# A change to a kernel

A Trainium2 kernel in raw Bass. Each change is traced through the code before it is run; then its result is given, and at the end why.

## The inputs

From the reference program:

~~~python
kernel_name = 'mk_perceiver_d2_seqx_r8_5a59be'
~~~

The reference program's inputs, by name, type and shape:

~~~text
x: float32 [16, 64, 256]
ctx_512: float32 [16, 1601, 64]
L0_xattn_Wq: float32 [2048, 256]
L0_xattn_w_kc_q: float32 [16, 128, 192]
L0_xattn_w_kc_kv: float32 [16, 128, 64]
L0_xattn_W_qr: float32 [16, 192, 64]
L0_xattn_W_kr: float32 [16, 64, 64]
L0_xattn_Wo: float32 [256, 2048]
L0_attn_W_q: float32 [256, 256]
L0_attn_W_k: float32 [256, 256]
L0_attn_W_v: float32 [256, 256]
L0_attn_W_o: float32 [256, 256]
L0_ffn_gate_w: float32 [16, 256]
L0_ffn_w_gate: float32 [16, 256, 176]
L0_ffn_w_up: float32 [16, 256, 176]
L0_ffn_w_down: float32 [16, 176, 256]
L0_ffn_sw_gate: float32 [256, 352]
L0_ffn_sw_up: float32 [256, 352]
L0_ffn_sw_down: float32 [352, 256]
L1_xattn_Wq: float32 [256, 256]
L1_xattn_Wkv_expand: float32 [512, 64]
L1_xattn_Wout: float32 [256, 256]
L1_attn_ln_w: float32 [256]
L1_attn_ln_b: float32 [256]
L1_attn_Wk: float32 [256, 256]
L1_attn_Wv: float32 [256, 256]
L1_attn_Wr: float32 [256, 256]
L1_attn_Wo: float32 [256, 256]
L1_attn_mix_k: float32 [256]
L1_attn_mix_v: float32 [256]
L1_attn_mix_r: float32 [256]
L1_attn_time_decay: float32 [256]
L1_attn_current_token_weight: float32 [256]
L1_ffn_gate_w: float32 [64, 256]
L1_ffn_gu_w: float32 [64, 128, 256]
L1_ffn_dp_w: float32 [64, 256, 64]
L1_ffn_sh_gate_w: float32 [64, 256]
L1_ffn_sh_up_w: float32 [64, 256]
L1_ffn_sh_down_w: float32 [256, 64]
L1_ffn_sh_gate1_w: float32 [1, 256]
~~~

## The kernel

This version passes the check below. Parts that the changes do not touch are left out, as marked.

~~~python
from contextlib import ExitStack
import concourse.bass as bass
from concourse import mybir
F32 = mybir.dt.float32
F32R = mybir.dt.float32r
BF16 = mybir.dt.bfloat16
ALU = mybir.AluOpType
ACT = mybir.ActivationFunctionType
AX = mybir.AxisListType
P = 128
BATCH, SEQ, HID = 16, 64, 256
TOK = BATCH * SEQ
TILES = TOK // P
HC = HID // P
BLK = 512
EPS = 1e-5
NEG = -1.0e30
HEADS = 16
KEYS, DC, DCQ, RR, DK = 1601, 64, 192, 64, 128
KT = -(-KEYS // P)
# ... lines 21 to 26 left out
DH = HID // HEADS
# ... lines 28 to 39 left out
    def link(ins):
        n[0] += 1
        ins.then_inc(sem, 1)
        eng.wait_ge(sem, n[0])
    return link
def layernorm(nc, sems, name, X, ident, outs, affine=None, s_affine=None, twice=False, loads=None, x_load=None):
    with ExitStack() as ctx:
        sb = lambda n, s, d=F32: ctx.enter_context(nc.sbuf_tensor(f"{name}_{n}", s, d))
        sem = lambda n: sems(f"{name}_{n}")
# ... lines 49 to 55 left out
        with nc.Block() as block:
# ... lines 57 to 61 left out
            def _(dve):
# ... lines 63 to 93 left out
                for g in range(4):
                    c, half = g % 2, g // 2
                    cols = slice(half * BLK, half * BLK + BLK)
                    if len(outs) == 2:
                        dve.wait_ge(s_hi, g + 1)
                        dve.tensor_tensor(outs[1][:, c, cols], psT[g][:, :], outs[0][:, c, cols].bitcast(F32),
                                          ALU.subtract).then_inc(s_lo, 1)
                    elif g % 2:
                        dve.wait_ge(s_tr, g + 1)
                        if affine is None:
                            dve.tensor_copy(outs[0][:, c, cols], psT[g][:, :]).then_inc(s_lo, 1)
                        else:
                            w, b = affine
                            dve.tensor_scalar(outs[0][:, c, cols], psT[g][:, :], w[:, c:c + 1], b[:, c:c + 1],
                                              ALU.mult, ALU.add).then_inc(s_lo, 1)
# ... lines 109 to 119 left out
            def _(act):
# ... lines 121 to 125 left out
                for g in range(4):
                    c, half = g % 2, g // 2
                    cols = slice(half * BLK, half * BLK + BLK)
                    if len(outs) == 2:
                        act.wait_ge(s_tr, g + 1)
                        act.activation(outs[0][:, c, cols], psT[g][:, :], ACT.Copy).then_inc(s_hi, 1)
                    elif g % 2 == 0:
                        act.wait_ge(s_tr, g + 1)
                        if affine is None:
                            act.activation(outs[0][:, c, cols], psT[g][:, :], ACT.Copy).then_inc(s_hi, 1)
                        else:
                            w, b = affine
                            act.activation(outs[0][:, c, cols], psT[g][:, :], ACT.Identity,
                                           scale=w[:, c:c + 1], bias=b[:, c:c + 1]).then_inc(s_hi, 1)
def load_latents(sp, src, raw, s_raw, b):
    sp.dma_start(raw[:, 0:KT - 1, :],
# ... lines 142 to 164 stand in the diff
    sb = lambda n, s: ctx.enter_context(nc.sbuf_tensor("lw_" + n, s, F32))
    return {
        "wqrT": sb("wqr", [RR, HEADS, DCQ]),
        "wkrT": sb("wkr", [RR, HEADS, DC]),
        "wkcqT": sb("wkcq", [DCQ // 2, 2, HEADS, DK]),
        "wq": sb("wq", [DK, HEADS, HID]),
        "wkckv": sb("wkv", [DK, HEADS, DC]),
        "woT": sb("wo", [DK, HEADS, HID]),
    }
def latent_weights(nc, sems, ident, M, V, w, s_w, src, raw, s_raw, rope, s_rope):
    with ExitStack() as ctx:
        sb = lambda n, s, d=F32: ctx.enter_context(nc.sbuf_tensor("lw_" + n, s, d))
        sem = lambda n: sems("lw_" + n)
        CC = DCQ // 2
        PAIRS = HEADS // 2
        wqr, wkr, wkcq, wq, wkv, wo = (w[n] for n in ("wqrT", "wkrT", "wkcqT", "wq", "wkckv", "woT"))
# ... lines 181 to 186 left out
        s_t1, s_t1s, s_t2T, s_t2Ts, s_t2, s_t2s, s_mT, s_mTs, s_m, s_ms, s_v, s_vs = (
            sem(n) for n in ("t1", "t1s", "t2T", "t2Ts", "t2", "t2s", "mT", "mTs", "m", "ms", "v", "vs"))
# ... lines 189 to 280 left out
def latent_attention(nc, sems, X, xnT, ident, M, V, src, raw, s_raw, KV, rope, s_rope):
    with ExitStack() as ctx:
        sb = lambda n, s, d=F32: ctx.enter_context(nc.sbuf_tensor("la_" + n, s, d))
        sem = lambda n: sems("la_" + n)
        ps = lambda n, w: ctx.enter_context(nc.psum_tensor("la_" + n, [P, w], F32))
# ... lines 286 to 298 left out
        psS = [ps(f"psS{i}", BLK) for i in range(2)]
# ... lines 300 to 326 left out
        def rows(kt):
# ... lines 328 to 372 left out
        def exponents(pe, u, qt, kt):
            first = isinstance(u, int) and u == 0
            bb, m = qt // 2 % 2, rows(kt)
# ... lines 376 to 411 left out
        with nc.Block() as block:
# ... lines 413 to 449 left out
            def _(pe):
# ... lines 451 to 463 left out
                def step(i, qt, last):
# ... lines 465 to 474 left out
                    for n, (kind, slot, g) in enumerate(rounds_of(qt, last)):
                        bank = (psM, psE[2])[n]
# ... lines 477 to 499 left out
            def _(act):
                def misc(number, kind, slot, g, source):
# ... lines 502 to 509 left out
                    else:
                        for b in range(2):
                            for half in range(2):
                                view, bank = q_views(slot, g, half, b, source)
# ... lines 514 to 521 left out
                def exps(u, qt, kt):
                    later = not (isinstance(u, int) and u < 2)
                    if kt == 0 and later:
                        act.wait_ge(s_pv, u - 1)
                        act.wait_ge(s_part, u - 1)
                    act.wait_ge(s_tp, KT * u + kt + 1)
                    act.activation(weights_of(qt, kt), psE[kt % 3][0:rows(kt), :], ACT.Exp).then_inc(s_ex, 1)
# ... lines 529 to 552 left out
            def _(dve):
# ... lines 554 to 560 left out
                def misc(number, kind, slot, g, source):
# ... lines 562 to 569 left out
                    else:
                        for b in range(2):
                            for half in range(2):
                                view, bank = q_views(slot, g, half, b, source)
# ... lines 574 to 576 left out
                def maxima(u, c0, c1):
# ... lines 578 to 588 left out
                    dve.tensor_reduce(mt[:, :, 64:65], nm[:, :, :], AX.X, ALU.max, negate=True).then_inc(s_m, 1)
                def quotient(u, qt, b, halves=(0, 1)):
                    for half in halves:
                        q, h = slice(half * P, half * P + P), 4 * (qt % 2) + 2 * half
                        if half == 0:
                            dve.wait_ge(s_pv, u + 1)
                            dve.wait_ge(s_sm, u + 1)
                        dve.reciprocal(rsum[:, q], psV[qt % 2][:, QP + half * P:QP + half * P + P]).then_inc(s_rs, 1)
                        dve.wait_ge(s_rs, 2 * u + half + 1)
                        dve.tensor_tensor(ctx_all[:, h:h + 2, bass.ds(b, 1), :].rearrange("p j b s -> p j (b s)"),
                                          psV[qt % 2][:, q].rearrange("p (j s) -> p j s", j=2),
                                          rsum[:, q].rearrange("p (j s) -> p j s", j=2), ALU.mult).then_inc(s_ctx, 1)
# ... lines 601 to 606 left out
                    misc(2 + g, "Q", 0, g, BANKS0[2 + g])
                maxima(1, 0, 4)
                def turn(i, last):
                    for qt in range(QB):
                        u = i * QB + qt
                        if not (last and qt == QB - 1):
                            maxima(u + 1, 4, 16)
# ... lines 614 to 623 stand in the diff
                            misc(R0 + 2 * u + 1, *todo[1], psE[2])
                        if ahead:
                            maxima(u + 2, 2, 4)
                        if done:
                            quotient(*done, (1,))
                turn(0, False)
                with dve.Fori(1, TURNS - 1) as i:
                    turn(i, False)
                turn(TURNS - 1, True)
                quotient(QUADS - 1, QB - 1, BATCH - 1)
        s_o, s_x = sem("o"), sem("x")
        psO = [psS[0], psM]
        with nc.Block() as block:
            @block.tensor
            def _(pe):
                for t in range(TILES):
# ... lines 640 to 645 left out
                    last.then_inc(s_o, 1)
            @block.vector
            def _(dve):
                for t in range(TILES):
                    dve.wait_ge(s_o, t + 1)
                    dve.tensor_tensor(X[:, t, :], X[:, t, :], psO[t % 2][:, 0:HID], ALU.add).then_inc(s_x, 1)
def head_attention(nc, sems, name, X, qin, ident, wq, s_w, mask_value, keys, values, out_w):
    shared = values is None
    with ExitStack() as ctx:
        sb = lambda n, s, d=F32: ctx.enter_context(nc.sbuf_tensor(f"{name}_{n}", s, d))
        sem = lambda n: sems(f"{name}_{n}")
        ps = lambda n: ctx.enter_context(nc.psum_tensor(f"{name}_{n}", [P, BLK], F32))
        HPC = HEADS // HC
        PAIRS = HEADS // 2
        scale = 1.0 / float(DH) ** 0.5
        wk, kin, wv = keys
# ... lines 662 to 669 stand in the diff
        E = [sb(f"E{i}", [P, HEADS, SEQ]) for i in range(2)]
        mx, sm, rs = (sb(n, [P, HEADS]) for n in ("mx", "sm", "rs"))
        if shared:
            v = sb("v", [P, TILES, HID])
            pbar = sb("pbar", [P, 2, SEQ])
# ... lines 675 to 681 stand in the diff
        oT = sb("oT", [P, HC, P])
        psP = [ps("psP0"), ps("psP1")]
        psS = [[ps(f"psS{i}{c}") for c in range(HC)] for i in range(2)]
        psT = [ps("psT0"), ps("psT1")]
# ... lines 686 to 693 stand in the diff
            @block.gpsimd
            def _(pool):
                link = chain(pool, s_pool)
                link(pool.memset(headmask[:, :], 1.0))
                link(pool.memset(causal[:, :, :], 0.0))
                if shared:
                    link(pool.memset(blockmask[:, :], 0.0))
# ... lines 701 to 730 stand in the diff
                def bank():
                    if n >= 2:
                        pe.wait_ge(s_pe, n - 1)
# ... lines 734 to 740 stand in the diff
                            ics = range(HC) if kk == P else range(1)
                            for ic in ics:
                                m = rhs[:, ic, blk * BLK:(blk + 1) * BLK] if kk == P else rhs[:, blk * BLK:(blk + 1) * BLK]
                                l = w[:, ic, oc * P:(oc + 1) * P] if kk == P else w[:, oc * P:(oc + 1) * P]
# ... lines 745 to 762 stand in the diff
                        last = pe.matmul(psP[1][:, 0:HID], qin[:, ic, g * P:(g + 1) * P], wv[:, ic, :],
                                         start=(ic == 0), stop=(ic == HC - 1))
                    last.then_inc(s_p, 1)
                def tail(k, T):
                    if k == 1 and shared:
                        pe.wait_ge(s_a, T + 1)
                        if T:
                            pe.wait_ge(s_ae, T)
# ... lines 771 to 777 stand in the diff
                            for j in range(4):
                                last = pe.transpose(psT[g][:, j * P:(j + 1) * P],
                                                    E[T % 2][:, 8 * g + 2 * j:8 * g + 2 * j + 2, :].rearrange(
                                                        "p h k -> p (h k)"), ident[:, :])
                            last.then_inc(s_b, 1)
                    elif k == 2 and shared:
                        pe.wait_ge(s_pe, n + T + 1)
                        pe.wait_ge(s_ae, T + 1)
                        if T:
                            pe.wait_ge(s_oe, T)
                        for c in range(HC):
                            last = pe.matmul(psT[1][:, c * P:(c + 1) * P], v[:, T, c * P:(c + 1) * P], pbT[:, :],
                                             start=True, stop=True)
                        last.then_inc(s_o, 1)
                    elif k == 2:
# ... lines 793 to 803 stand in the diff
                        pe.wait_ge(s_o, T + 1)
                        if T:
                            pe.wait_ge(s_oe, T)
                        if T >= 2:
                            pe.wait_ge(s_fe, T - 1)
                        for c in range(HC):
                            last = pe.transpose(psP[1][:, c * P:(c + 1) * P], Os[:, c * P:(c + 1) * P], ident[:, :])
                        last.then_inc(s_D2, 1)
                    elif k == 4 and not shared:
                        pe.wait_ge(s_oe, T + 1)
                        if T:
                            pe.wait_ge(s_fe, T)
                        for c in range(HC):
                            last = pe.matmul(psP[1][:, HID:2 * HID], oT[:, c, :], out_w[:, c, :],
                                             start=(c == 0), stop=(c == HC - 1))
                        last.then_inc(s_f, 1)
                    elif k == 3 and shared:
                        pe.wait_ge(s_oe, T + 1)
                        if T:
                            pe.wait_ge(s_fe, T)
                        for c in range(HC):
                            last = pe.matmul(psP[0][:, 0:HID], oT[:, c, :], out_w[:, c, :],
# ... lines 826 to 847 stand in the diff
                            tail(k, T)
                    if step + 1 < TILES:
                        scores(step + 1)
                    if shared and step < TILES:
                        values(step)
                    for k, T in reversed(steps(step)):
                        if k in (1, 2):
                            tail(k, T)
# ... lines 856 to 890 stand in the diff
                        elif k == 1 and not shared:
                            if T:
                                act.wait_ge(s_be, T)
                            for g in range(2):
                                act.wait_ge(s_b, 2 * T + g + 1)
                                act.activation(AT[:, 4 * g:4 * g + 4, :].rearrange("p j q -> p (j q)"), psT[g][:, :],
                                               ACT.Copy).then_inc(s_ae, 1)
                        elif k == 2 and shared:
                            act.wait_ge(s_o, T + 1)
                            if T:
# ... lines 901 to 946 stand in the diff
                            dve.tensor_tensor(X[:, T, :], X[:, T, :], o, ALU.add).then_inc(s_fe, 1)
                    for k, T in steps(step):
                        if k == 1 and shared:
# ... lines 950 to 964 stand in the diff
                                dve.wait_ge(s_En, T)
                            dve.reciprocal(rs[:, :], sm[:, :]).then_inc(s_rs, 1)
                    for k, T in steps(step):
                        if k == 1 and shared:
                            dve.wait_ge(s_b, T + 1)
                            if T:
                                dve.wait_ge(s_o, T)
                            dve.tensor_tensor(pbT[:, :], psT[0][:, 0:P], blockmask[:, :], ALU.mult).then_inc(s_ae, 1)
def experts(nc, sems, name, X, ident, stream, router, cdram, E, K, NT, gated, out=None, s_out=None):
    with ExitStack() as ctx:
        sb = lambda n, s, d=F32: ctx.enter_context(nc.sbuf_tensor(f"{name}_{n}", s, d))
        sem = lambda n: sems(f"{name}_{n}")
        ps = lambda n: ctx.enter_context(nc.psum_tensor(f"{name}_{n}", [P, BLK], F32))
# ... lines 978 to 1027 left out
        H = TILES // 2
# ... lines 1029 to 1036 left out
        with nc.Block() as block:
# ... lines 1038 to 1099 left out
            def _(pe):
# ... lines 1101 to 1139 left out
                def gate_or_up(o, slot, k, tok, signal):
                    for c in range(HC):
                        cols = slice((2 * k + c) * P, (2 * k + c + 1) * P)
# ... lines 1143 to 1145 left out
                def down(r_done, slot, blk, first, final):
                    cols = [slice(4 * P + oc * P, 5 * P + oc * P) for oc in range(HC)]
# ... lines 1148 to 1387 left out
def time_mix(nc, sems, X, xT, w, cols, s_w):
    with ExitStack() as ctx:
        sb = lambda n, s, d=F32: ctx.enter_context(nc.sbuf_tensor("tm_" + n, s, d))
        sem = lambda n: sems("tm_" + n)
# ... lines 1392 to 1402 left out
        bank = [ctx.enter_context(nc.psum_tensor(f"tm_ps{i}", [P, BLK], F32)) for i in range(8)]
        (s_dch, s_ach, s_mix, s_pr, s_ev, s_pd, s_shift, s_dec, s_start, s_u, s_exp, s_kv, s_cv, s_B, s_rw, s_o, s_x, s_z) = (
            sem(n) for n in ("dch", "ach", "mix", "pr", "ev", "pd", "shift", "dec", "start", "u", "exp", "kv", "cv", "B",
                             "rw", "o", "x", "z"))
        starts = lambda x, c: x[:, c, :].rearrange("p (b t) -> p b t", t=SEQ)[:, :, 0:1]
        rest = lambda x, c: x[:, c, :].rearrange("p (b t) -> p b t", t=SEQ)[:, :, 1:SEQ]
        before = lambda x, c: x[:, c, :].rearrange("p (b t) -> p b t", t=SEQ)[:, :, 0:SEQ - 1]
        with nc.Block() as block:
# ... lines 1411 to 1476 left out
            def _(dve):
# ... lines 1478 to 1492 left out
                dve.tensor_scalar(shift[:, 3, :], cols["current_token_weight"], -1.0, None, ALU.mult).then_inc(s_shift, 1)
                mix(1)
                dve.wait_ge(s_z, 4)
                for c in range(HC):
# ... lines 1497 to 1499 left out
                    dve.tensor_tensor(rest(u, c), rest(k, c), before(norm, c), ALU.subtract).then_inc(s_u, 1)
                mix(2)
                for c in range(HC):
# ... lines 1503 to 1518 left out
                    dve.tensor_tensor(B[:, c, :], B[:, c, :], ec[:, c, :], ALU.add).then_inc(s_B, 1)
# ... lines 1520 to 1526 left out
                for T in range(TILES):
                    dve.wait_ge(s_o, T + 1)
                    dve.tensor_tensor(X[:, T, :], X[:, T, :], bank[T][:, 0:HID], ALU.add).then_inc(s_x, 1)
def perceiver(nc, src, out, cdram):
    with ExitStack() as top:
        sb = lambda n, s, d=F32: top.enter_context(nc.sbuf_tensor(n, s, d))
        sem = lambda n: nc.alloc_semaphore(n)
        sems = Semaphores(nc)
        X = sb("X", [P, TILES, HID])
        ident = sb("ident", [P, P])
        s_x = [sem(f"x_in{k}") for k in range(2)]
        s_const, s_out = sem("const"), sem("out")
        x_view = src["x"].rearrange("(t p) h -> p t h", p=P)
        with ExitStack() as ctx:
            s1 = lambda n, s, d=F32: ctx.enter_context(nc.sbuf_tensor(n, s, d))
# ... lines 1542 to 1553 stand in the diff
                with nc.Block() as block:
                    @block.gpsimd
                    def _(pool):
                        pool.memset(ident[:, :], 0.0).then_inc(s_const, 1)
                        pool.wait_ge(s_const, 1)
                        pool.affine_select(out=ident[:, :], in_=ident[:, :], compare_op=ALU.not_equal, fill=1.0,
                                           base=0, pattern=[[-1, P]], channel_multiplier=1)
                        pool.memset(raw[:, KT - 1, :], 0.0)
                        for t in KV:
                            pool.memset(t[:, KT, :], 0.0)
                    @block.sync
                    def _(sp):
                        for k in range(2):
                            sp.dma_start(X[:, 4 * k:4 * k + 4, :], x_view[:, 4 * k:4 * k + 4, :]).then_inc(s_x[k], 16)
# ... lines 1568 to 1579 stand in the diff
            sems.recycle()
        with ExitStack() as ctx:
            s2 = lambda n, s, d=F32: ctx.enter_context(nc.sbuf_tensor(n, s, d))
            xnT = s2("a0_xnT", [P, HC, TOK])
            w = {n: s2(n, [P, HC, HID]) for n in ("a0_wq", "a0_wk", "a0_wv", "a0_wo")}
            s_w = {n: sems("w_" + n) for n in w}
            def loads(sp):
                for n in w:
                    sp.dma_start(w[n][:], src[n]).then_inc(s_w[n], 16)
            layernorm(nc, sems, "ln1", X, ident, (xnT,), loads=loads)
            head_attention(nc, sems, "a0", X, xnT, ident, w["a0_wq"], list(s_w.values()), -1.0e9,
                           (w["a0_wk"], xnT, w["a0_wv"]), None, w["a0_wo"])
        with ExitStack() as ctx:
            experts(nc, sems, "f0", X, ident, src["f0_stream"], src["f0_router"], cdram[0], 16, 4, 25, False)
            sems.recycle()
        with ExitStack() as ctx:
# ... lines 1596 to 1600 left out
            s_w = {n: sems("w_" + n) for n in w}
            def loads(sp):
                for n in w:
                    sp.dma_start(w[n][:], src[n]).then_inc(s_w[n], 16)
            layernorm(nc, sems, "ln3", X, ident, (xnT,), loads=loads)
            head_attention(nc, sems, "x1", X, xnT, ident, w["x1_wq"], list(s_w.values()), NEG,
                           (w["x1_wk"], w["x1_lat"], w["x1_wv"]), "latent", w["x1_wo"])
        with ExitStack() as ctx:
            s5 = lambda n, s, d=F32: ctx.enter_context(nc.sbuf_tensor(n, s, d))
            xT = s5("tm_xT", [P, HC, TOK])
            w = [s5(f"tm_w{n}", [P, HC, HID]) for n in "kvro"]
            cols = s5("tm_cols", [P, 7, HC])
            names = ("ln_w", "ln_b", "mix_k", "mix_v", "mix_r", "time_decay", "current_token_weight")
            col = {n: cols[:, i, :] for i, n in enumerate(names)}
            s_w = [sems(f"tm_w{n}_in") for n in "kvro"]
            s_cols = sems("tm_cols_in")
            def loads(sp):
                sp.dma_start(cols[:], src["tm_cols"]).then_inc(s_cols, 16)
                for n, t, s in zip("kvro", w, s_w):
                    sp.dma_start(t[:], src["tm_w" + n]).then_inc(s, 16)
                sp.wait_ge(s_cols, 16)
            layernorm(nc, sems, "ln4", X, ident, (xT,), affine=(col["ln_w"], col["ln_b"]), s_affine=s_cols, twice=True,
                      loads=loads)
            time_mix(nc, sems, X, xT, w, col, s_w)
        with ExitStack() as ctx:
            experts(nc, sems, "f1", X, ident, src["f1_stream"], src["f1_router"], cdram[1], 64, 8, 33, True, out, s_out)
def rope_tables():
    import numpy as np
    f = np.float32
    inv = (f(1.0) / np.power(f(10000.0), (np.arange(0, DC, 2, dtype=f) / f(DC)).astype(f)).astype(f)).astype(f)
    angle = (np.arange(KEYS, dtype=f)[:, None] * inv[None, :]).astype(f).astype(np.float64)
    sin = np.repeat(np.sin(angle), 2, axis=-1)
    cos = np.repeat(np.cos(angle), 2, axis=-1)
    sin[:, :DC // 2] *= -1
    tiles = []
    for t in (cos, sin):
        full = np.zeros((KT * P, DC), f)
        full[:KEYS] = t
        tiles.append(np.ascontiguousarray(full.reshape(KT, P, DC).transpose(1, 0, 2)))
    return tiles
def kernel(**inputs):
    import numpy as np
    import concourse.bacc as bacc
    from concourse.bass_utils import run_bass_kernel_spmd
    a = {k: np.asarray(v) for k, v in inputs.items()}
    arrays = layouts(a)
    nc = bacc.Bacc("TRN2", target_bir_lowering=False, num_devices=1)
    arrays = {k: np.ascontiguousarray(v) for k, v in arrays.items()}
    src = {k: nc.dram_tensor("in_" + k, v.shape, mybir.dt.from_np(v.dtype), kind="ExternalInput").ap()
           for k, v in arrays.items()}
    out = nc.dram_tensor("out", (TOK, HID), F32, kind="ExternalOutput").ap()
    cdram = [nc.dram_tensor(n, (e, TOK), F32, kind="Internal").ap() for n, e in (("f0_combine", 17), ("f1_combine", 65))]
    perceiver(nc, src, out, cdram)
    r = run_bass_kernel_spmd(nc, [{"in_" + k: v for k, v in arrays.items()}], core_ids=[0])
# ... lines 1655 to 1662 stand in the diff
    d["wq"] = a["L0_xattn_Wq"].reshape(HEADS, DK, HID).transpose(1, 0, 2)
    d["wkckv"] = a["L0_xattn_w_kc_kv"].transpose(1, 0, 2)
    d["woT"] = a["L0_xattn_Wo"].reshape(HID, HEADS, DK).transpose(2, 1, 0)
    by_chunk = lambda w: w.reshape(HC, P, -1).transpose(1, 0, 2)
    for n, k in (("a0_wq", "W_q"), ("a0_wk", "W_k"), ("a0_wv", "W_v"), ("a0_wo", "W_o")):
        d[n] = by_chunk(a["L0_attn_" + k])
    d["x1_wq"] = by_chunk(a["L1_xattn_Wq"].T)
    d["x1_wo"] = by_chunk(a["L1_xattn_Wout"].T)
    d["x1_wk"], d["x1_wv"] = a["L1_xattn_Wkv_expand"][:HID].T, a["L1_xattn_Wkv_expand"][HID:].T
    d["x1_lat"] = a["ctx_512"][:, :SEQ].transpose(2, 0, 1).reshape(DC, TOK)
# ... lines 1673 to 1675 left out
    d["tm_cols"] = np.stack([a["L1_attn_" + n].reshape(HC, P).T for n in names], axis=1)
    def stream(gate, up, down, NT):
        f = np.float32
        s = np.zeros((NT, P, 6 * P), f)
        H = gate.shape[1]
        pad = lambda m, ax: np.pad(m, [(0, NT * P - H if i == ax else 0) for i in range(2)])
        for at, m in ((0, gate), (2 * P, up)):
# ... lines 1683 to 1685 left out
    E, I, NT = 16, 176, 25
# ... lines 1687 to 1691 left out
    E, I, NT = 64, 64, 33
# ... lines 1693 to 1701 left out
~~~

## The check

Each version is built for the chip and then run in the instruction-level simulator with its race detector on. The run must end, and the outputs must be finite and agree with the reference within bounds. A version can fail by a data race, a semaphore race, a deadlock, NaN or inf, wrong values, a read of memory that it has not written, or a refusal by the build. The simulator fills memory that was never written with NaN and refuses most reads of bytes that still belong to an earlier tile.

## Change 1, to the kernel above

~~~diff
--- before.py
+++ after.py
@@ -142,23 +142,19 @@
                  src["ctx"][b, 0:(KT - 1) * P, :].rearrange("(t p) d -> p t d", p=P)).then_inc(s_raw, 16)
     sp.dma_start(raw[0:KLAST, KT - 1, :], src["ctx"][b, (KT - 1) * P:KEYS, :]).then_inc(s_raw, 16)
 PIECES = ((0, 6), (6, KT))
-def make_rope(nc, sems, ctx, raw, s_raw, cosN, sinN, KV):
-    rope_t = ctx.enter_context(nc.sbuf_tensor("rope_t", [P, 2, 7, DC], F32))
+def make_rope(nc, sems, ctx, raw, s_raw, table, KV):
+    rope_t = ctx.enter_context(nc.sbuf_tensor("rope_t", [P, 7, 2 * DC], F32))
     s_rope = sems("rope")
     s_prod = sems("rope_products")
-    H = DC // 2
     def piece(pool, b, bk, u):
         k0, k1 = PIECES[u]
         n = k1 - k0
         if u == 0:
             pool.wait_ge(s_raw, 32 * b + 32)
-        ta, tb = rope_t[:, 0, 0:n, :], rope_t[:, 1, 0:n, :]
-        c, s = cosN[:, k0:k1, :], sinN[:, k0:k1, :]
-        pool.tensor_tensor(ta, raw[:, k0:k1, :], c, ALU.mult).then_inc(s_prod, 1)
-        pool.tensor_tensor(tb[:, :, 0:H], raw[:, k0:k1, H:DC], s[:, :, 0:H], ALU.mult).then_inc(s_prod, 1)
-        pool.tensor_tensor(tb[:, :, H:DC], raw[:, k0:k1, 0:H], s[:, :, H:DC], ALU.mult).then_inc(s_prod, 1)
-        pool.wait_ge(s_prod, (b * 2 + u) * 3 + 3)
-        pool.tensor_tensor(KV[bk % 4][:, k0:k1, :], ta, tb, ALU.add).then_inc(s_rope, 1)
+        both = rope_t[:, 0:n, :]
+        pool.tensor_tensor(both, raw[:, k0:k1, :], table[:, k0:k1, :], ALU.mult).then_inc(s_prod, 1)
+        pool.wait_ge(s_prod, b * 2 + u + 1)
+        pool.tensor_tensor(KV[bk % 4][:, k0:k1, :], both[:, :, 0:DC], both[:, :, DC:2 * DC], ALU.add).then_inc(s_rope, 1)
         pool.wait_ge(s_rope, b * 2 + u + 1)
     return piece, s_rope
 def latent_weight_buffers(nc, ctx):
@@ -614,10 +610,12 @@
                         todo = rounds_of(qt, last)
                         ahead = not (last and qt >= QB - 2)
                         done = () if isinstance(u, int) and u == 0 else (u - 1, qt - 1, i * BODY + (qt - 1) // 2)
-                        if done:
+                        if done and not qt % 2:
                             quotient(*done, (0,))
                         if todo:
                             misc(R0 + 2 * u, *todo[0], psM)
+                        if done and qt % 2:
+                            quotient(*done, (0,))
                         if ahead:
                             maxima(u + 2, 0, 2)
                         if todo:
@@ -662,8 +660,9 @@
         kdim = kin.shape[0]
         qT = sb("qT", [P, HC, TOK])
         kT = sb("kT", [P, HC, TOK])
-        kblk = sb("kblk", [P, HC, BATCH, HPC, SEQ])
-        headmask = sb("headmask", [P, HPC])
+        HPR = HPC // 2
+        kblk = sb("kblk", [P, HC, BATCH, HPR, SEQ])
+        headmask = sb("headmask", [P, HPR])
         identb = sb("identb", [P, P], BF16)
         causal = sb("causal", [P, HPC, SEQ], BF16)
         D = [sb(f"D{i}", [P, HEADS, SEQ]) for i in range(2)]
@@ -675,7 +674,9 @@
             pbT = sb("pbT", [P, P])
             blockmask = sb("blockmask", [P, P])
         else:
-            vblk = sb("vblk", [P, BATCH, PAIRS, 2, DH])
+            VW = 2 * DH + 2
+            vblk = sb("vblk", [P, BATCH, PAIRS, VW])
+            rsx = sb("rsx", [P, PAIRS, 2])
             AT = sb("AT", [P, PAIRS, P])
             Os = sb("Os", [P, HID])
         scratch = sb("scratch", [P, 1])
@@ -686,8 +687,16 @@
         s_pool, s_c2, s_z, s_p, s_pe, s_kb, s_kbp, s_s, s_dch, s_D, s_E, s_rs, s_En, s_free = (
             sem(n) for n in ("pool", "c2", "z", "p", "pe", "kb", "kbp", "s", "dch", "D", "E", "rs", "En", "free"))
         s_a, s_ae, s_b, s_be, s_o, s_oe, s_f, s_fe = (sem(n) for n in ("a", "ae", "b", "be", "o", "oe", "f", "fe"))
-        s_D2 = sem("D2")
+        s_D2, s_vd, s_vz = sem("D2"), sem("vd"), sem("vz")
         NV = TILES if shared else BATCH // 2
+        def latent_rows(g, half):
+            rows = slice(64 * half, 64 * half + 64)
+            return (vblk[rows, 2 * g:2 * g + 2, :, half * DH:(half + 1) * DH],
+                    psP[g % 2][rows, :].rearrange("p (b j a d) -> p b j a d", b=2, j=PAIRS, a=2)[:, :, :, half, :])
+        def spread_keys(eng, blk, c, a):
+            return eng.tensor_scalar(kblk[:, c, 8 * blk:8 * blk + 8, a, :],
+                                     kT[:, c, blk * BLK:(blk + 1) * BLK].rearrange("p (b s) -> p b s", s=SEQ),
+                                     headmask[:, a:a + 1], None, ALU.mult)
         def steps(T):
             return [(k, T - k) for k in range(5) if 0 <= T - k < TILES]
         with nc.Block() as block:
@@ -701,30 +710,40 @@
                     for k in range(2):
                         link(pool.memset(blockmask[64 * k:64 * k + 64, 64 * k:64 * k + 64], 1.0))
                 else:
-                    pool.memset(vblk[:, :, :, :, :], 0.0).then_inc(s_z, 1)
-                link(pool.affine_select(out=headmask[:, :], in_=headmask[:, :], compare_op=ALU.is_ge, fill=0.0,
-                                        base=0, pattern=[[-DH, HPC]], channel_multiplier=1))
-                link(pool.affine_select(out=headmask[:, :], in_=headmask[:, :], compare_op=ALU.is_ge, fill=0.0,
-                                        base=DH - 1, pattern=[[DH, HPC]], channel_multiplier=-1))
+                    pool.memset(vblk[:, :, :, :], 0.0).then_inc(s_vz, 1)
+                for k in range(2):
+                    rows = headmask[64 * k:64 * k + 64, :]
+                    link(pool.affine_select(out=rows, in_=rows, compare_op=ALU.is_ge, fill=0.0,
+                                            base=0, pattern=[[-DH, HPR]], channel_multiplier=1))
+                    link(pool.affine_select(out=rows, in_=rows, compare_op=ALU.is_ge, fill=0.0,
+                                            base=DH - 1, pattern=[[DH, HPR]], channel_multiplier=-1))
                 for k in range(2):
                     link(pool.affine_select(out=causal[64 * k:64 * k + 64], in_=causal[64 * k:64 * k + 64],
                                             compare_op=ALU.is_ge, fill=mask_value, base=0,
                                             pattern=[[0, HPC], [-1, SEQ]], channel_multiplier=1))
                 pool.memset(scratch[:, :], 0.0).then_inc(s_c2, 1)
+                pool.wait_ge(s_c2, 1)
+                if not shared:
+                    pool.wait_ge(s_vz, 1)
+                    for k in range(2):
+                        last = pool.memset(vblk[64 * k:64 * k + 64, :, :, 2 * DH + k:2 * DH + k + 1], 1.0)
+                    last.then_inc(s_z, 1)
+                    pool.wait_ge(s_z, 2)
                 for blk in range(2):
-                    pool.wait_ge(s_pe, (0 if shared else 4) + 2 * (blk + 1))
-                    for b in range(8 * blk + 1, 8 * blk + 8, 2):
-                        for c in range(HC):
-                            last = pool.tensor_tensor(
-                                kblk[:, c, b, :, :],
-                                kT[:, c, b * SEQ:(b + 1) * SEQ].unsqueeze(1).broadcast_to([P, HPC, SEQ]),
-                                headmask[:, :].unsqueeze(2).broadcast_to([P, HPC, SEQ]), ALU.mult)
-                        last.then_inc(s_kbp, 1)
-                for T in range(TILES):
+                    for c in range(HC):
+                        pool.wait_ge(s_pe, 2 * blk + c + 1)
+                        last = spread_keys(pool, blk, c, HPR - 1)
+                    last.then_inc(s_kbp, 1)
+                for T in range(TILES if shared else 0):
                     pool.wait_ge(s_rs, T + 1)
                     e = E[T % 2]
-                    pool.tensor_tensor(e[:, :, :], e[:, :, :], rs[:, :].unsqueeze(2).broadcast_to([P, HEADS, SEQ]),
-                                       ALU.mult).then_inc(s_En, 1)
+                    link(pool.tensor_tensor(e[:, :, :], e[:, :, :], rs[:, :].unsqueeze(2).broadcast_to([P, HEADS, SEQ]),
+                                            ALU.mult))
+                    for half in (8, 4, 2):
+                        last = pool.tensor_tensor(e[:, 0:half, :], e[:, 0:half, :], e[:, half:2 * half, :], ALU.add)
+                        if half > 2:
+                            link(last)
+                    last.then_inc(s_En, 1)
             @block.tensor
             def _(pe):
                 n = 0
@@ -734,7 +753,7 @@
                     return psP[n % 2]
                 for s in s_w:
                     pe.wait_ge(s, 16)
-                for w, rhs, kk in ((wk, kin, kdim), (wq, qin, P)) if shared else ((wq, qin, P), (wk, kin, kdim)):
+                for w, rhs, kk in ((wk, kin, kdim), (wq, qin, P)):
                     for blk in range(2):
                         for oc in range(HC):
                             o = bank()
@@ -745,18 +764,20 @@
                                 last = pe.matmul(o[:, :], l, m, start=(ic == 0), stop=(ic == ics[-1]))
                             last.then_inc(s_p, 1)
                             n += 1
-                for g in range(0 if shared else NV):
-                    o = bank()
-                    for k in range(4):
-                        bb, half = k // 2, k % 2
-                        b = 2 * g + bb
-                        last = pe.matmul(o[64 * half:64 * half + 64, bb * HID:(bb + 1) * HID],
-                                         kin[:, b * SEQ:(b + 1) * SEQ], wv[:, :], start=True, stop=True)
-                    last.then_inc(s_p, 1)
-                    n += 1
                 pe.wait_ge(s_pe, n)
                 pe.wait_ge(s_c2, 1)
                 pe.wait_ge(s_z, 1 if shared else 2)
+                def latent_values():
+                    for g in range(NV):
+                        if g >= 2:
+                            pe.wait_ge(s_pe, n + g - 1)
+                            pe.wait_ge(s_vd, g - 1)
+                        for k in range(4):
+                            bb, half = k // 2, k % 2
+                            b = 2 * g + bb
+                            last = pe.matmul(psP[g % 2][64 * half:64 * half + 64, bb * HID:(bb + 1) * HID],
+                                             kin[:, b * SEQ:(b + 1) * SEQ], wv[:, :], start=True, stop=True)
+                        last.then_inc(s_p, 1)
                 def values(g):
                     pe.wait_ge(s_pe, n + g)
                     for ic in range(HC):
@@ -771,7 +792,7 @@
                         pe.transpose(psT[0][:, 0:P], pbar[:, :, :].rearrange("p a k -> p (a k)"),
                                      ident[:, :]).then_inc(s_b, 1)
                     elif k == 1:
-                        pe.wait_ge(s_En, T + 1)
+                        pe.wait_ge(s_E, T + 1)
                         for g in range(2):
                             if T:
                                 pe.wait_ge(s_ae, 2 * T - 1 + g)
@@ -793,11 +814,14 @@
                         pe.wait_ge(s_ae, 2 * T + 2)
                         if T:
                             pe.wait_ge(s_o, T)
-                        for p in range(PAIRS):
+                        else:
+                            pe.wait_ge(s_pe, n + NV)
+                            pe.wait_ge(s_vd, NV)
+                        for at in range(PAIRS):
+                            p = at // 2 % 2 * 4 + at // 4 * 2 + at % 2
                             for bb in range(2):
-                                last = pe.matmul(psP[0][64 * bb:64 * bb + 64, 32 * p:32 * p + 32],
-                                                 AT[:, p, 64 * bb:64 * bb + 64],
-                                                 vblk[:, 2 * T + bb, p, :, :].rearrange("p a d -> p (a d)"),
+                                last = pe.matmul(psP[0][64 * bb:64 * bb + 64, VW * p:VW * p + VW],
+                                                 AT[:, at, 64 * bb:64 * bb + 64], vblk[:, 2 * T + bb, p, :],
                                                  start=True, stop=True)
                         last.then_inc(s_be, 1)
                     elif k == 3 and not shared:
@@ -826,22 +850,27 @@
                                              start=(c == 0), stop=(c == HC - 1))
                         last.then_inc(s_f, 1)
                 def scores(T):
-                    pe.wait_ge(s_kb, T + 1)
-                    pe.wait_ge(s_kbp, T + 1)
+                    pe.wait_ge(s_kb, T // 4 + 1)
+                    pe.wait_ge(s_kbp, T // 4 + 1)
                     if T >= 2:
                         pe.wait_ge(s_D, T - 1)
+                    for j in range(2):
+                        for bb in range(2):
+                            pe.matmul(psS[T % 2][j][64 * bb:64 * bb + 64, :], identb[:, 64 * bb:64 * bb + 64],
+                                      causal[:, :, :].rearrange("p h k -> p (h k)"), start=True, stop=False)
                     for c in range(HC):
-                        for bb in range(2):
-                            pe.matmul(psS[T % 2][c][64 * bb:64 * bb + 64, :], identb[:, 64 * bb:64 * bb + 64],
-                                      causal[:, :, :].rearrange("p h k -> p (h k)"), start=True, stop=False)
-                        for bb in range(2):
-                            b = 2 * T + bb
-                            last = pe.matmul(psS[T % 2][c][64 * bb:64 * bb + 64, :],
-                                             qT[:, c, b * SEQ:(b + 1) * SEQ],
-                                             kblk[:, c, b, :, :].rearrange("p h k -> p (h k)"),
-                                             start=False, stop=True)
+                        for j in range(2):
+                            rows, cols = slice(64 * j, 64 * j + 64), slice(c * HPR * SEQ, (c + 1) * HPR * SEQ)
+                            for bb in range(2):
+                                b = 2 * T + bb
+                                last = pe.matmul(psS[T % 2][j][64 * bb:64 * bb + 64, cols],
+                                                 qT[rows, c, b * SEQ:(b + 1) * SEQ],
+                                                 kblk[rows, c, b, :, :].rearrange("p h k -> p (h k)"),
+                                                 start=False, stop=(c == HC - 1))
                     last.then_inc(s_s, 1)
                 scores(0)
+                if not shared:
+                    latent_values()
                 for step in range(TILES + 4):
                     for k, T in steps(step):
                         if k >= 3:
@@ -856,35 +885,32 @@
             @block.scalar
             def _(act):
                 n = 0
-                for dst in (kT, qT) if shared else (qT, kT):
+                for dst in (kT, qT):
                     for blk in range(2):
                         for oc in range(HC):
                             act.wait_ge(s_p, n + 1)
                             act.activation(dst[:, oc, blk * BLK:(blk + 1) * BLK], psP[n % 2][:, :],
                                            ACT.Copy).then_inc(s_pe, 1)
                             n += 1
+                def exps(T):
+                    act.wait_ge(s_D, T + 1)
+                    if T >= 2:
+                        if shared:
+                            act.wait_ge(s_a, T - 1)
+                        else:
+                            act.wait_ge(s_b, 2 * T - 2)
+                    act.activation(E[T % 2][:, :, :], D[T % 2][:, :, :], ACT.Exp, scale=scale).then_inc(s_E, 1)
                 if not shared:
+                    exps(0)
                     act.wait_ge(s_z, 2)
-                for g in range(0 if shared else NV):
-                    act.wait_ge(s_p, n + 1)
-                    for half in range(2):
-                        src_ = psP[n % 2][64 * half:64 * half + 64, :].rearrange(
-                            "p (b j a d) -> p b j a d", b=2, j=PAIRS, a=2)
-                        for bb in range(2):
-                            last = act.activation(vblk[64 * half:64 * half + 64, 2 * g + bb, :, half, :],
-                                                  src_[:, bb, :, half, :], ACT.Copy)
-                    last.then_inc(s_pe, 1)
-                    n += 1
+                    for g in range(NV):
+                        act.wait_ge(s_p, n + g + 1)
+                        act.activation(*latent_rows(g, 0), ACT.Copy).then_inc(s_pe, 1)
                 for step in range(TILES + 4):
                     for k, T in steps(step):
                         if k == 0:
-                            act.wait_ge(s_D, T + 1)
-                            if T >= 2:
-                                if shared:
-                                    act.wait_ge(s_a, T - 1)
-                                else:
-                                    act.wait_ge(s_b, 2 * T - 2)
-                            act.activation(E[T % 2][:, :, :], D[T % 2][:, :, :], ACT.Exp, scale=scale).then_inc(s_E, 1)
+                            if shared or T:
+                                exps(T)
                             if shared:
                                 act.wait_ge(s_p, n + T + 1)
                                 act.activation(v[:, T, :], psP[1][:, 0:HID], ACT.Copy).then_inc(s_pe, 1)
@@ -901,46 +927,58 @@
                                 act.wait_ge(s_f, T)
                             act.activation(oT[:, :, :].rearrange("p c t -> p (c t)"), psT[1][:, 0:HID],
                                            ACT.Copy).then_inc(s_oe, 1)
-                        elif k == 2:
-                            act.wait_ge(s_be, T + 1)
+                        elif k == 3 and not shared:
+                            act.wait_ge(s_D2, T + 1)
                             if T:
-                                act.wait_ge(s_D2, T)
-                            act.activation(Os[:, :], psP[0][:, 0:HID], ACT.Copy).then_inc(s_o, 1)
+                                act.wait_ge(s_f, T)
+                            act.activation(oT[:, :, :].rearrange("p c t -> p (c t)"), psP[1][:, 0:HID],
+                                           ACT.Copy).then_inc(s_oe, 1)
             @block.vector
             def _(dve):
                 link = chain(dve, s_dch)
                 dve.tensor_copy(identb[:, :], ident[:, :]).then_inc(s_z, 1)
                 dve.wait_ge(s_c2, 1)
                 for blk in range(2):
-                    dve.wait_ge(s_pe, (0 if shared else 4) + 2 * (blk + 1))
-                    for b in range(8 * blk, 8 * blk + 8, 2):
-                        for c in range(HC):
-                            last = dve.tensor_tensor(
-                                kblk[:, c, b, :, :],
-                                kT[:, c, b * SEQ:(b + 1) * SEQ].unsqueeze(1).broadcast_to([P, HPC, SEQ]),
-                                headmask[:, :].unsqueeze(2).broadcast_to([P, HPC, SEQ]), ALU.mult)
-                        last.then_inc(s_kb, 1)
+                    for c in range(HC):
+                        dve.wait_ge(s_pe, 2 * blk + c + 1)
+                        for a in range(HPR - 1):
+                            last = spread_keys(dve, blk, c, a)
+                    last.then_inc(s_kb, 1)
+                def differences(T):
+                    s3 = [psS[T % 2][c][:, :].rearrange("p (h k) -> p h k", h=HPC) for c in range(HC)]
+                    dve.wait_ge(s_s, T + 1)
+                    if T and not shared:
+                        dve.wait_ge(s_D, T)
+                    for c in range(HC):
+                        last = dve.tensor_reduce(mx[:, c * HPC:(c + 1) * HPC], s3[c], AX.X, ALU.max)
+                    link(last)
+                    if T >= 2:
+                        dve.wait_ge(s_E, T - 1)
+                    for c in range(HC):
+                        last = dve.tensor_tensor(D[T % 2][:, c * HPC:(c + 1) * HPC, :], s3[c],
+                                                 mx[:, c * HPC:(c + 1) * HPC].unsqueeze(2).broadcast_to([P, HPC, SEQ]),
+                                                 ALU.subtract)
+                    last.then_inc(s_D, 1)
+                if not shared:
+                    differences(0)
+                    dve.wait_ge(s_z, 2)
+                    for g in range(NV):
+                        dve.wait_ge(s_p, 8 + g + 1)
+                        dve.tensor_copy(*latent_rows(g, 1)).then_inc(s_vd, 1)
                 for step in range(TILES + 4):
                     for k, T in steps(step):
-                        if k == 0:
-                            s3 = [psS[T % 2][c][:, :].rearrange("p (h k) -> p h k", h=HPC) for c in range(HC)]
-                            dve.wait_ge(s_s, T + 1)
-                            for c in range(HC):
-                                last = dve.tensor_reduce(mx[:, c * HPC:(c + 1) * HPC], s3[c], AX.X, ALU.max)
-                            link(last)
-                            if T >= 2:
-                                dve.wait_ge(s_E, T - 1)
-                            for c in range(HC):
-                                last = dve.tensor_tensor(D[T % 2][:, c * HPC:(c + 1) * HPC, :], s3[c],
-                                                         mx[:, c * HPC:(c + 1) * HPC].unsqueeze(2).broadcast_to(
-                                                             [P, HPC, SEQ]), ALU.subtract)
-                            last.then_inc(s_D, 1)
-                        if k == 3 and not shared:
-                            dve.wait_ge(s_D2, T + 1)
+                        if k == 0 and (shared or T):
+                            differences(T)
+                        if k == 2 and not shared:
+                            dve.wait_ge(s_be, T + 1)
+                            outs = psP[0][:, 0:PAIRS * VW].rearrange("p (j w) -> p j w", w=VW)
+                            link(dve.reciprocal(rsx[:, :, :], outs[:, :, 2 * DH:VW]))
                             if T:
-                                dve.wait_ge(s_f, T)
-                            dve.tensor_copy(oT[:, :, :].rearrange("p c t -> p (c t)"),
-                                            psP[1][:, 0:HID]).then_inc(s_oe, 1)
+                                dve.wait_ge(s_D2, T)
+                            dve.tensor_tensor(Os[:, :].rearrange("p (j a d) -> p j a d", j=PAIRS, a=2),
+                                              outs[:, :, 0:2 * DH].rearrange("p j (a d) -> p j a d", a=2),
+                                              rsx[:, :, :].unsqueeze(3).broadcast_to([P, PAIRS, 2, DH]),
+                                              ALU.mult).then_inc(s_o, 1)
                         if k == (3 if shared else 4):
                             dve.wait_ge(s_f, T + 1)
                             o = psP[0][:, 0:HID] if shared else psP[1][:, HID:2 * HID]
@@ -950,15 +988,11 @@
                             dve.wait_ge(s_En, T + 1)
                             if T:
                                 dve.wait_ge(s_b, T)
-                            for a in range(2):
-                                last = dve.tensor_reduce(pbar[:, a, :], E[T % 2][:, :, :].rearrange("p h k -> p k h"),
-                                                         AX.X, ALU.add) if a == 0 else \
-                                    dve.tensor_copy(pbar[:, 1, :], pbar[:, 0, :])
-                                if a == 0:
-                                    link(last)
-                            last.then_inc(s_a, 1)
+                            e = E[T % 2]
+                            dve.tensor_tensor(pbar[:, :, :], e[:, 0:1, :].broadcast_to([P, 2, SEQ]),
+                                              e[:, 1:2, :].broadcast_to([P, 2, SEQ]), ALU.add).then_inc(s_a, 1)
                     for k, T in steps(step):
-                        if k == 0:
+                        if k == 0 and shared:
                             dve.wait_ge(s_E, T + 1)
                             link(dve.tensor_reduce(sm[:, :], E[T % 2][:, :, :], AX.X, ALU.add))
                             if T:
@@ -1542,12 +1576,12 @@
             xnT = s1("xnT", [P, HC, TOK])
             M = s1("M", [P, HC, HEADS, DC])
             V = s1("V", [P, 8, HID])
-            cosN, sinN = s1("cosN", [P, KT, DC]), s1("sinN", [P, KT, DC])
-            raw = s1("raw", [P, KT, DC])
+            table = s1("rope_table", [P, KT, 2 * DC])
+            raw = s1("raw", [P, KT, 2 * DC])
             KV = [s1(f"KV{i}", [P, KT + 1, DC]) for i in range(4)]
             s_raw = sems("raw")
             s_tab = sems("rope_tables")
-            rope, s_rope = make_rope(nc, sems, ctx, raw, s_raw, cosN, sinN, KV)
+            rope, s_rope = make_rope(nc, sems, ctx, raw, s_raw, table, KV)
             with ExitStack() as wctx:
                 w = latent_weight_buffers(nc, wctx)
                 s_w = {n: sems("w_" + n) for n in w}
@@ -1568,12 +1602,11 @@
                 def loads(sp):
                     for n in ("wqrT", "wkrT"):
                         sp.dma_start(w[n][:], src[n]).then_inc(s_w[n], 16)
-                    sp.dma_start(cosN[:], src["cosN"]).then_inc(s_tab, 16)
-                    sp.dma_start(sinN[:], src["sinN"]).then_inc(s_tab, 16)
+                    sp.dma_start(table[:], src["rope_table"]).then_inc(s_tab, 16)
                     load_latents(sp, src, raw, s_raw, 0)
                     for n in ("wkcqT", "wq", "wkckv", "woT"):
                         sp.dma_start(w[n][:], src[n]).then_inc(s_w[n], 16)
-                    sp.wait_ge(s_tab, 32)
+                    sp.wait_ge(s_tab, 16)
                 layernorm(nc, sems, "ln0", X, ident, (xnT,), loads=loads, x_load=s_x)
                 latent_weights(nc, sems, ident, M, V, w, s_w, src, raw, s_raw, rope, s_rope)
             latent_attention(nc, sems, X, xnT, ident, M, V, src, raw, s_raw, KV, rope, s_rope)
@@ -1655,8 +1688,9 @@
     return r.results[0]["out"].reshape(BATCH, SEQ, HID)
 def layouts(a):
     import numpy as np
-    cosN, sinN = rope_tables()
-    d = {"x": a["x"].reshape(TOK, HID), "ctx": a["ctx_512"], "cosN": cosN, "sinN": sinN}
+    swapped = np.concatenate([a["ctx_512"][..., DC // 2:], a["ctx_512"][..., :DC // 2]], axis=-1)
+    d = {"x": a["x"].reshape(TOK, HID), "ctx": np.concatenate([a["ctx_512"], swapped], axis=-1),
+         "rope_table": np.concatenate(rope_tables(), axis=-1)}
     d["wqrT"] = a["L0_xattn_W_qr"].transpose(2, 0, 1)
     d["wkrT"] = a["L0_xattn_W_kr"].transpose(2, 0, 1)
     d["wkcqT"] = a["L0_xattn_w_kc_q"].reshape(HEADS, DK, 2, DCQ // 2).transpose(3, 2, 0, 1)
~~~

### Trace

1. Inventory, in diff order.
   - `make_rope`: `rope_t` becomes [P,7,128], with one product and one add per piece. `s_prod` now counts one per piece.
   - DVE `turn`: the half-0 `quotient` moves behind `misc` when `qt` is odd.
   - `head_attention` buffers: `kblk`/`headmask` shrink to HPR=4, `vblk` gets VW=34, `rsx` is new, and `s_vd`/`s_vz` are new.
   - Pool: per-half head masks, ones columns, `spread_keys` for a=3, and head folding in the shared case.
   - PE: keys first, `latent_values`, permuted pairs, and row-split scores into `psS[T%2][j]`.
   - ACT: `exps(0)` early, half of the V copies, and the `oT` copy.
   - DVE: three key slices, `differences`, the other V half, normalisation from `psP[0]`, and pbar from two slices.
   - Top level and host: `table`, a wide `raw`, `s_tab` at 16, and the swapped context.

2. Rope. `raw` holds [ctx | swapped] and `table` holds [cos | sin], so `both[0:DC]` is ctx*cos and the second half is swapped*sin. This equals the old ta and tb. The first trip (b=0,u=0) waits `s_prod` 1, the next waits 2, and b=15,u=1 waits 32, each met by one increment per piece. `rope_t` is rewritten only after `pool.wait_ge(s_rope, b * 2 + u + 1)`. The last tile's rows past KLAST=65 come from `pool.memset(raw[:, KT - 1, :], 0.0)`, which covers the new width. `s_tab` receives one DMA and is waited at 16. Growth is 13*64*4 = 3328 bytes for `raw`; the table and `rope_t` keep their size.

3. Can the moved `quotient` block? Its semaphores `s_rs` and `s_ctx` still rise in the same order. It needs `s_pv` at u, and `psV` of u-1 is next rewritten for u+1. PE's waits in that step are left out, and nothing printed makes round 2u depend on this quotient.

4. Masks. For each 64-row half, p-16a>=0 and 15+16a-p>=0 select head a of four. The links order these operations, and `s_c2` comes after them. DVE writes a=0..2 and Pool writes a=3, in disjoint slices. For blk 0 both wait `s_pe` 1 and 2, for blk 1 they wait 3 and 4; PE and ACT now make kT first, so those are the kT blocks. Scores T=0..3 wait 1 and T=4..7 wait 2 of `s_kb`/`s_kbp`, which matches eight batches per block.

5. Score layout. `psS[.][j]` columns c*256+a*64 hold head 8c+4j+a, so E position is 8j+4c+a. Pair at=4j+2c+r must be head pair 4c+2j+r, and `at // 2 % 2 * 4 + at // 4 * 2 + at % 2` gives exactly that. For at=2 it gives 4, and for at=5 it gives 3. The causal matmul with start covers all 512 columns of each 64-partition half, then both c parts accumulate. The Trainium skill's PSUM page says a start clears the bank over the written quadrants, and here the only starts precede all accumulation. Row tile j writes only bank j, so the two row tiles never meet in one bank. The c=0 columns never get stop=True, but the same page says that flag has no observable effect on hardware.

6. Shared folding. Slices 16->8->4->2 are linked, and the last add raises `s_En`. pbar adds slices 0 and 1 into both copies, giving the sum over all heads in any order. ACT rewrites E only after `s_a` T-1, pbar after `s_b` T, and `rs` after `s_En` T.

7. `vblk`. It is zeroed, `s_vz` is waited, then rows of half k get ones at column 32+k, and `s_z` reaches 2 together with DVE's increment. ACT and DVE both wait 2 before writing columns 0:16 and 16:32 in their row halves. For g=2 PE waits `s_pe` 9 and `s_vd` 1, for g=7 it waits 14 and 6; each is the release of the same bank's previous group. ACT and DVE read different quadrants of one bank, which the PSUM page allows. Tail 2 at T=0 waits 16 and 8, which covers all groups.

8. Normalisation. Eight pairs of 34 columns take 272 columns of `psP[0]`. Column 32+a sums head a, because AT rows of half a meet ones only there. `rsx` is linked before use. Its next write waits `s_be` T+1, and PE reached that after `s_o` T, so the old reader has finished. Os is rewritten after `s_D2` T. DVE's `mx` is guarded by `s_D` T.

9. Is `psP[1]` safe now that ACT takes the oT copy? PE transposes of T wait `s_oe` T and `s_fe` T-1. The final matmul of T-1 finishes before the ACT copy of T, through `act.wait_ge(s_f, T)`. The next transposes wait for DVE's add of T-1. Every PE write is therefore ordered against both readers.

10. One pair is left: ACT reading `psP[1][:, 0:HID]` and DVE reading `psP[1][:, HID:2 * HID]`. At step 10 both wait on `s_f` 7 and may start together on all partitions. The PSUM page counts reads by two engines of one bank and quadrant as a collision on the chip. No address overlaps and neither access writes, so values are unaffected under ordinary race rules. This is the one real exposure.

11. Cycle check at step s=5. PE tail 3 (T=2) needs `s_o` 3, `s_oe` 2 and `s_fe` 1, all from step 4. Tail 4 (T=1) needs `s_oe` 2 and `s_fe` 1. DVE tail 2 (T=3) needs `s_be` 4 and `s_D2` 3, both PE step 5 work needing only earlier DVE steps. At the start, DVE `differences(0)` needs `scores(0)`, which precedes `latent_values`, and ACT `exps(0)` precedes its copies. Nothing cycles.

12. Weighing. Layout, counts and initial writes close. The riskiest new access for hazards with a writer is the ACT oT read of `psP[1]`, closed by `act.wait_ge(s_f, T)` and PE's `s_oe`/`s_fe` waits. The read-against-read pair of step 10 is a possible bank conflict if the check counts it. The forecast leans to a pass, with B as the alternative.

Verdict before the run: it passes the check (chance of passing: 69 in 100).

### Result

The version failed with a data race.

~~~text
PsumBankConflict: PSUM bank conflict (core 0): Activation READ(x1_psP1) and the earlier DVE READ(x1_psP1) both use PSUM bank 1, partitions 0-31, and nothing orders them: the earlier instruction is DVE instruction #1311 and engine Activation is only synchronized with DVE instructions through #1308.
Prior Instruction I-11426 : DVE TensorTensor wait:S[x1_f]>=1 out=[dt.float32@X_set:[[2048, 128], [1, 256]]] in=[dt.float32@X_set:[[2048, 128], [1, 256]], dt.float32@x1_psP1_set+256:[[512, 128], [1, 256]]] op=AluOpType.add  update:S[x1_fe]++1
Current Instruction I-11289 : ACT Activation wait:S[x1_f]>=1 out=[dt.float32@x1_oT_set:[[256, 128], [1, 256]]] in=[dt.float32@x1_psP1_set:[[512, 128], [1, 256]], 0, 1, 0] func=ActivationFunctionType.Copy  update:S[x1_oe]++1
~~~

## Trying a fix

Step 10 found this pair. The message catches it first at `x1_f` 1: ACT's `oT` copy for T=1 against DVE's `X` add for T=0, both in `x1_psP1`. The repair here orders that copy after the add; waiting on `s_fe` also implies `s_f`.

~~~diff
--- before.py
+++ after.py
@@ -931,5 +931,5 @@
                             act.wait_ge(s_D2, T + 1)
                             if T:
-                                act.wait_ge(s_f, T)
+                                act.wait_ge(s_fe, T)
                             act.activation(oT[:, :, :].rearrange("p c t -> p (c t)"), psP[1][:, 0:HID],
                                            ACT.Copy).then_inc(s_oe, 1)
~~~

`s_fe` T follows DVE's add of T-1, which itself waited for `s_f` T, so the PSUM reads are ordered and `oT` stays protected. In the other direction the add of T follows PE's `s_oe` T+1 wait. DVE reaches that add through PE work of the same step that needs only earlier ACT steps, so no cycle appears. The remaining risk is a later fault that the conflict hid, such as wrong values. Chance of passing: 88 in 100.

The patched version passed the check.

The run confirms that the new order satisfies the check and builds no deadlock; the patched version was not run on a chip. The patch cures the fault: in the unshared case each `oT` copy after the first now waits for DVE's previous residual add, and `s_fe` T still implies `s_f` T. It gives up the overlap of those two `psP[1]` reads and keeps every other part of the change. The printed code shows no second place to mend.

## Why change 1 failed

The deciding rule is in the Trainium skill's PSUM page: two engines may not access one bank and quadrant at once, reads included. By that page a chip is harmed when they overlap: `PSUM_COLLISION`, and colliding reads mostly return wrong data. On a chip, not run.

Before the change DVE made the `oT` copy as well, so both reads of the bank stood on one engine's queue.

The trace in hindsight. Step 10 found the exact pair and its shared wait, then excused it: "No address overlaps and neither access writes, so values are unaffected under ordinary race rules." That applied byte-overlap rules to PSUM. The same step had cited the page that counts such reads as a collision, and that page also says the readers mostly get wrong data even at disjoint columns. The printed check does not name a PSUM bank conflict, but the page's rule does, so step 12's "if the check counts it" was no ground for leaning to a pass.

Step 10 traced only the last meeting, at loop step 10; the first comes at loop step 4.

To carry over. When a change moves a PSUM read from one engine to another, list every access of that bank and quadrant by another engine, and require waits, direct or through a third engine, that order each pair, even if both only read and the columns are disjoint. A semaphore count that releases both readers does not by itself order them.
